# A change to a kernel

A Trainium2 kernel in raw Bass. Each change is traced through the code before it is run; then its result is given, and at the end why.

## The inputs

From the reference program:

~~~python
kernel_name = 'mk_flamingo_gated_d1_seqx_r8_492b33'
~~~

The reference program's inputs, by name, type and shape:

~~~text
x: float32 [16, 100, 128]
ctx_768: float32 [16, 1444, 96]
g_xattn: float32 [1]
g_ffn: float32 [1]
L0_xattn_w_q: float32 [128, 1024]
L0_xattn_w_k: float32 [96, 1024]
L0_xattn_w_v: float32 [96, 1024]
L0_xattn_w_o: float32 [1024, 128]
L0_xattn_b_o: float32 [128]
L0_ffn_norm1_w: float32 [128]
L0_ffn_norm2_w: float32 [128]
L0_ffn_wq: float32 [128, 128]
L0_ffn_wk: float32 [128, 128]
L0_ffn_wv: float32 [128, 128]
L0_ffn_wo: float32 [128, 128]
L0_ffn_router_w: float32 [128, 8]
L0_ffn_sh_gate: float32 [128, 256]
L0_ffn_sh_up: float32 [128, 256]
L0_ffn_sh_down: float32 [256, 128]
L0_ffn_e_gate: float32 [8, 128, 256]
L0_ffn_e_up: float32 [8, 128, 256]
L0_ffn_e_down: float32 [8, 256, 128]
~~~

## The kernel

This version passes the check below. Parts that the changes do not touch are left out, as marked.

~~~python
from contextlib import ExitStack
from math import log
import concourse.bass as bass
from concourse import mybir
F32 = mybir.dt.float32
F16 = mybir.dt.float16
ALU = mybir.AluOpType
ACT = mybir.ActivationFunctionType
AX = mybir.AxisListType
LN_EPS = 1e-5
RMS_EPS = 1e-6
P = 128
def flamingo_kernel(nc, x, ctx, g_xattn, g_ffn, w_q, w_k, w_v, w_o, b_o, norm1_w, norm2_w,
                    wq, wk, wv, wo, router_w, sh_gate, sh_up, sh_down, e_gate, e_up, e_down, out):
    B, S, D = x.shape
    KV, C = ctx.shape[1:]
    DH = 64
    H = w_q.shape[1] // DH
    DS = D // H
    E, _, F = e_gate.shape
    NF = F // P
    FULL = KV // P
    REM = KV - FULL * P
    CH = FULL + 1
    HALF = H // 2
    GW = 4 * S
    ROWS = H * S
    UNITS = 2 * CH
    RT = -(-ROWS // P)
    MW = 512
    MP = -(-KV // MW)
    SHIFT = 10 * log(2.0) * DH ** 0.5
    YB = [(0, 1, 2), (3, 4, 5), (6, 7)]
    YW = D + 1
    plan = {i: [] for i in range(UNITS)}
    for n, i in enumerate((3, 4, 5)):
        plan[i].append(("y1", n))
    for n, i in enumerate((15, 16, 17)):
        plan[i].append(("y0", n))
    plan[5].append(("ln", 0))
    plan[6].append(("xf", 0))
    for n, i in enumerate((7, 8, 9, 10, 11, 12, 13, 14, 15, 16, 18, 19, 20, 22)):
        plan[i].append(("f", n))
    plan[20].append(("rs", 0))
    plan[21].append(("h2", 0))
    for n, i in enumerate((2, 2, 3)):
        plan[i].append(("t", n))
    for n, i in enumerate((3, 4, 4, 5)):
        plan[i].append(("q", n))
    NPU = RT * MP
    for n in range(NPU):
        plan[6 + n * 16 // NPU].append(("p", n))
    plan[22].append(("m", 0))
    PREP = [("t", n) for n in range(3)] + [("q", n) for n in range(4)] + \
           [("p", n) for n in range(NPU)] + [("m", 0)]
    LAST = [("y1", n) for n in range(3)] + [("ln", 0), ("xf", 0)] + [("f", n) for n in range(13)] + \
           [("rs", 0), ("h2", 0), ("f", 13)]
    NO_BANK = ("ln", "xf", "rs", "h2")
    KINDS_FIRST = ("y0", "t", "q", "p", "m")
    KINDS_LAST = ("y0", "y1", "f") + NO_BANK
    flat = [u for i in range(UNITS) for u in plan[i] if u[0] not in NO_BANK]
    A = len(flat)
    A_FIRST = sum(u[0] in KINDS_FIRST for u in flat)
    A_LAST = sum(u[0] in KINDS_LAST for u in flat)
    AT_FIRST = len(PREP)
    AT_LOOP = AT_FIRST + A_FIRST
    END = AT_LOOP + A * (B - 2) + A_LAST
    TOTAL = END + sum(u[0] not in NO_BANK for u in LAST)
    def numbered(units):
        k, at = 0, {}
        for u in units:
            at[u] = k
            k += u[0] not in NO_BANK
        return at
    def steps(kind):
        kinds = {"first": KINDS_FIRST, "last": KINDS_LAST}.get(kind)
        by_place = [[u for u in plan[i] if kinds is None or u[0] in kinds] for i in range(UNITS)]
        at = numbered([u for us in by_place for u in us])
        thirds = [[us[len(us) * k // 3:len(us) * (k + 1) // 3] for k in range(3)] for us in by_place]
        return thirds, at
    def aux_base(b, kind):
        return {"prep": 0, "first": AT_FIRST, "end": END}.get(kind, None if isinstance(b, str) else (b - 1) * A + AT_LOOP)
    ODD = {"prep": 0, "first": AT_FIRST % 2, "odd": AT_LOOP % 2, "even": (AT_LOOP + A) % 2,
           "last": (AT_LOOP + A * (B - 2)) % 2, "end": END % 2}
    def batch_of(unit, b):
        return b + {"t": 1, "q": 1, "p": 1, "m": 1, "y0": 0}.get(unit[0], -1)
    F_STEPS = ["stats", "aggr", "xf", "h", "qT", "v", "mx0", "mx1", "mx2", "mx3", "rc",
               "stats2", "aggr2", "h2"]
    NFS = len(F_STEPS)
    P_STEPS = ["var+eps", "rstd", "rstd2", "ms", "ms+eps", "r", "rr", "mean2", "ms2", "ms2+eps", "r2"]
    NPS = len(P_STEPS)
    SET_POOL = ["-1/2", "zero ident", "ident", "zero ident16", "ident16", "lnr", "Nh right", "Nh below",
# ... lines 93 to 95 left out
    SET_DVE = ["sum", "mean", "centred", "square", "sumsq", "lnvar", "xln", "bot", "wqT", "wkT", "wvT",
               "xlnT0", "xlnT1", "Mh0", "Mh1", "Nh0", "Nh1", "xlnT2", "xlnT3", "x1"]
    SET_PE = ["wqT", "wkT", "wvT", "xlnT0", "xlnT1", "Mh", "Nh", "xlnT2", "xlnT3"]
    Y_STEPS = 8
    EU = (E + 1) * NF
    with ExitStack() as stack:
        def sb(name, shape, dt=F32):
            return stack.enter_context(nc.sbuf_tensor(name, shape, dt))
        def sem(name):
            return stack.enter_context(nc.semaphore(name))
# ... lines 106 to 139 left out
        xf = sb("xf", [S, D])
# ... lines 141 to 147 left out
        pT = sb("pT", [S, 4, GW])
# ... lines 149 to 160 left out
        bo = sb("bo", [S, D])
        psum = stack.enter_context(nc.psum_tensor("psum", [P, 8, 512], F32))
        ACCB, AUXB = 4, 6
        names = ["w_in", "e_in", "set_pool", "set_dve", "set_act", "set_pe",
                 "ctx_in", "row_in", "split", "scores", "probs_hi", "probs_lo", "pv", "acc_out",
                 "aux_full", "aux_free", "hi_out", "max_step", "y_step", "f_step", "pool_step",
                 "exp_out", "logit_full", "top", "gu_full", "silu_out", "hid", "down_full", "sum2",
                 "fin", "out_done"]
        sm = {n: sem(n) for n in names}
        w_in, e_in, set_pool, set_dve, set_act, set_pe = (sm[n] for n in names[:6])
        ctx_in, row_in, split, scores, probs_hi, probs_lo, pv, acc_out = (sm[n] for n in names[6:14])
        aux_full, aux_free, hi_out, max_step, y_step, f_step, pool_step = (sm[n] for n in names[14:21])
        exp_out, logit_full, top, gu_full, silu_out, hid, down_full, sum2, fin, out_done = \
            (sm[n] for n in names[21:])
        def f_at(c, name):
            return c * NFS + (F_STEPS.index(name) + 1)
        def p_at(c, name):
            return c * NPS + (P_STEPS.index(name) + 1)
        def pcol(name):
            k = P_STEPS.index(name)
            return ps[:, k:k + 1]
        def set_wait(eng, signal, order, name):
            eng.wait_ge(signal, order.index(name) + 1)
        def wait_apart(eng, signal, value):
            if not isinstance(value, int):
                value = eng.to_reg(value)
                eng.wait_ge(w_in, 16)
            eng.wait_ge(signal, value)
        def batches(eng, body):
            body(0, "first", 0)
            with eng.Fori(0, (B - 2) // 2) as r:
                body(r * 2 + 1, "odd", 1)
                body(r * 2 + 2, "even", 0)
            body(B - 1, "last", 1)
        def groups(eng, body):
            body(0)
            with eng.Fori(1, B // 4) as q:
                body(q)
        def wait_past(eng, signal, value):
            if not (isinstance(value, int) and value == 0):
                eng.wait_ge(signal, value)
        def run_aux(aux, units, b, kind, parity):
            at = {"prep": numbered(PREP), "end": numbered(LAST)}.get(kind) or steps(kind)[1]
            base = aux_base(b, kind)
            for u in units:
                on = 0 if kind == "prep" else batch_of(u, b)
                near = 0 if kind == "prep" else batch_of(u, 0)
                aux(base + at[u], (ODD[kind] + at[u]) % 2, u, on, (parity + near) % 2,
                    lambda other: base + at[other])
        def cut(q, n):
            return slice(q * n, q * n + n) if isinstance(q, int) else bass.ds(q * n, n)
        def tok(b):
            return slice(b * S, b * S + S) if isinstance(b, int) else bass.ds(b * S, S)
        def bat(b, n=1):
            return slice(b, b + n) if isinstance(b, int) else bass.ds(b, n)
        def kc(j):
            m = P if j < FULL else REM
            return slice(j * P, j * P + m), m
        def rows_of(t):
            return min(P, ROWS - t * P)
        NSPLIT = 4
        W_LOADS, E_LOADS = 13, 2 * 2 + E + 1 + 2
        T_SUB, T_D = 2, 2 + 3 + E + 11 + 1
# ... lines 224 to 248 left out
        def _(sp):
            def load(dst, src, signal=w_in):
                sp.dma_start(dst, src).then_inc(signal, 16)
            def load_ctx(b):
                sp.dma_start(ctx_nat[:, 0:FULL, :], ctx[bat(b), 0:FULL * P, :].rearrange(
                    "b (p j) c -> p (b j) c", j=FULL)).then_inc(ctx_in, 16)
                sp.dma_start(ctx_nat[0:REM, FULL, :], ctx[bat(b), FULL * P:KV, :].rearrange(
                    "b r c -> (b r) c")).then_inc(ctx_in, 16)
            def send_row(b, parity, seq):
                sp.wait_ge(aux_free, seq + 1)
                sp.dma_start(qk_hi[parity][C:C + 1, 0:(RT - 1) * P], mrow[0:RT - 1, :]).then_inc(row_in, 16)
                sp.dma_start(qk_hi[parity][C:C + 1, (RT - 1) * P:ROWS],
                             mrow[RT - 1:RT, 0:rows_of(RT - 1)]).then_inc(row_in, 16)
            load(x1[:, :, :], x.rearrange("b s d -> s b d"))
            load_ctx(0)
            load(wq_nat, w_q)
# ... lines 265 to 275 left out
            for dst, many, one in ((wg, e_gate, sh_gate), (wu, e_up, sh_up)):
                load(dst[:, 0:E, :], many.rearrange("e d f -> d e f"), e_in)
                load(dst[:, E, :], one, e_in)
            for e in range(E):
                load(wd[:, e, :, :], e_down[e].rearrange("(a p) d -> p a d", p=P), e_in)
            load(wd[:, E, :, :], sh_down.rearrange("(a p) d -> p a d", p=P), e_in)
            send_row(0, 0, len(PREP) - 1)
            def body(b, kind, parity):
                if kind == "last":
                    return
                sp.wait_ge(hi_out, b * 7 + 3)
                sp.wait_ge(split, (b + 1) * NSPLIT)
                load_ctx(b + 1)
                if kind != "first":
                    sp.wait_ge(scores, b * UNITS)
                send_row(b + 1, 1 - parity, aux_base(b, kind) + steps(kind)[1][("m", 0)])
            batches(sp, body)
            for q in range(4):
                sp.wait_ge(fin, q + 1)
                sp.dma_start(out[4 * q:4 * q + 4].rearrange("b s d -> s b d"),
                             sqb[:, 4 * q:4 * q + 4, :]).then_inc(out_done, 16)
            sp.wait_ge(out_done, 64)
        @block.gpsimd
        def _(pool):
            g = nc.gpsimd
            def step(name, ins):
                ins.then_inc(set_pool, 1)
                set_wait(pool, set_pool, SET_POOL, name)
            def select(t, base, pattern, cm, op, fill):
                return g.affine_select(out=t[:, :], in_=t[:, :], compare_op=op, fill=fill, base=base,
                                       pattern=pattern, channel_multiplier=cm)
# ... lines 307 to 326 left out
            def split_ctx(b, kind, parity):
                wait_apart(pool, ctx_in, (b + 1) * 32)
                if kind not in ("prep", "first"):
                    wait_apart(pool, pv, (b - 1) * UNITS)
                for n, (r, js) in enumerate(((P, slice(0, FULL)), (REM, slice(FULL, CH)))):
                    g.tensor_copy(c_hi[parity][0:r, js, 0:C], ctx_nat[0:r, js, :]).then_inc(split, 1)
                    pool.wait_ge(split, b * NSPLIT + (2 * n + 1))
                    g.tensor_tensor(c_lo[parity][0:r, js, 0:C], ctx_nat[0:r, js, :],
                                    c_hi[parity][0:r, js, 0:C], ALU.subtract).then_inc(split, 1)
            def small(c, name, ins):
                ins.then_inc(pool_step, 1)
                wait_apart(pool, pool_step, p_at(c, name))
# ... lines 339 to 357 left out
            for name, w in (("wg", wg[:, :, :]), ("wu", wu[:, :, :]), ("rw", rw[:, :])):
                step(name, g.tensor_scalar(w, w, n2[:, 0:1], None, ALU.mult))
            def body(b, kind, parity):
                if kind != "last":
                    split_ctx(b + 1, kind, 1 - parity)
                if kind != "first":
                    norms(b - 1)
# ... lines 365 to 367 left out
        def _(pe):
# ... lines 369 to 406 left out
            def score_unit(b, parity, i):
# ... lines 408 to 424 left out
                t.then_inc(scores, 1)
            def pv_unit(b, parity, i, between=lambda: None):
                j = i % CH
                m = kc(j)[1]
                pe.wait_ge(probs_lo, b * UNITS + (i + 1))
                if i == 0:
                    pe.wait_ge(split, (b + 1) * NSPLIT)
                if j == 0 and not (isinstance(b, int) and b == 0 and i == 0):
                    pe.wait_ge(acc_out, b * 2 + i // CH)
                outs = [psum[:, ACCB + k, 0:GW] for k in range(2)]
                for w, p in ((c_hi, p_hi), (c_hi, p_lo), (c_lo, p_hi)):
                    for k in range(2):
                        t = mm(outs[k], w[parity][0:m, j, :], p[0:m, i % 3, k, :],
                               start=(j == 0 and w is c_hi and p is p_hi), stop=(j == CH - 1 and w is c_lo))
                    if w is c_hi and p is p_lo:
                        between()
                t.then_inc(pv, 1)
            def aux(seq, par, unit, b, parity, before):
                kind, n = unit
                if kind in NO_BANK:
                    return
                if not (isinstance(seq, int) and seq < 2):
                    pe.wait_ge(aux_free, seq - 1)
                bank = psum[:, AUXB + par, :]
                if kind == "t":
                    if n == 0:
                        pe.wait_ge(ctx_in, (b + 1) * 32)
                    for k in range(4):
                        m = kc(4 * n + k)[1]
                        t = tr(bank[0:C, k * P:k * P + m], ctx_nat[0:m, 4 * n + k, :], ident[0:m, 0:m])
                elif kind == "q":
                    for k in range(4):
                        t = mm(bank[0:C, k * S:(k + 1) * S], Mh[:, 4 * n + k, :], xlnT[:, tok(b)],
                               start=True, stop=True)
                elif kind == "p":
                    rt, part = divmod(n, MP)
                    if n == 0:
                        pe.wait_ge(aux_free, seq)
                    r = rows_of(rt)
                    w = min(MW, KV - part * MW)
                    t = mm(bank[0:r, 0:w], qk_hi[parity][0:C, rt * P:rt * P + r],
                           cT_hi[parity][0:C, part * MW:part * MW + w], start=True, stop=True)
                elif kind == "m":
                    pe.wait_ge(max_step, (b + 1) * 2)
# ... lines 469 to 474 left out
                        t = mm(bank[0:S, k * YW:(k + 1) * YW], acc_sb[half][:, h // 4, (h % 4) * S:(h % 4 + 1) * S],
                               Nh[:, half * HALF + h, :], start=True, stop=True)
                elif n == 0:
                    pe.wait_ge(f_step, f_at(b, "h"))
                    t = tr(bank[:, 0:S], hn[:, :], ident[0:S, 0:S])
                elif n == 1:
                    pe.wait_ge(aux_free, before(("f", 0)) + 1)
                    mm(bank[:, 0:S], sw[:, 0, :], hT[:, :], start=True, stop=True)
                    mm(bank[:, P:P + S], sw[:, 1, :], hT[:, :], start=True, stop=True)
                    t = mm(bank[0:S, 2 * P:3 * P], hT[:, :], sw[:, 2, :], start=True, stop=True)
                elif n < 6:
                    if n == 2:
                        pe.wait_ge(aux_free, before(("f", 1)) + 1)
                    t = mm(bank[0:S, 0:GW], qT[:, :], kbd[:, 4 * (n - 2):4 * (n - 1), :].rearrange("p a s -> p (a s)"),
                           start=True, stop=True)
                elif n < 10:
                    pe.wait_ge(exp_out, b * 4 + (n - 5))
                    for k in range(4):
                        t = tr(bank[0:S, k * S:(k + 1) * S], ex[:, n - 6, k, :], ident[0:S, 0:S])
                elif n == 10:
                    pe.wait_ge(aux_free, before(("f", 9)) + 1)
                    for h in range(H):
                        t = mm(bank[0:S, h * (DS + 1):(h + 1) * (DS + 1)], pT[:, h // 4, (h % 4) * S:(h % 4 + 1) * S],
                               v9[:, h, :], start=True, stop=True)
                elif n == 11:
                    pe.wait_ge(aux_free, before(("f", 10)) + 1)
                    t = tr(bank[:, 0:S], sctx[:, :, :].rearrange("p h d -> p (h d)"), ident[0:S, 0:S])
                elif n == 12:
                    pe.wait_ge(aux_free, before(("f", 11)) + 1)
                    t = mm(bank[0:S, 0:D], sctxT[:, :], sw[:, 3, :], start=True, stop=True)
                else:
                    pe.wait_ge(f_step, f_at(b, "h2"))
                    t = tr(bank[:, 0:S], hn2[:, :], ident[0:S, 0:S])
                t.then_inc(aux_full, 1)
            run_aux(aux, PREP, 0, "prep", 0)
            def body(b, kind, parity):
                for i in range(UNITS):
                    score_unit(b, parity, i)
                    one, two, three = steps(kind)[0][i]
                    run_aux(aux, one, b, kind, parity)
                    def middle():
                        run_aux(aux, two, b, kind, parity)
                    if i >= 2:
                        pv_unit(b, parity, i - 2, middle)
                    elif kind != "first":
                        pv_unit(b - 1, 1 - parity, UNITS - 2 + i, middle)
                    else:
                        middle()
                    run_aux(aux, three, b, kind, parity)
            batches(pe, body)
            for i in (UNITS - 2, UNITS - 1):
                pv_unit(B - 1, 1, i)
            run_aux(aux, LAST, B, "end", 0)
            pe.wait_ge(aux_free, TOTAL)
            set_wait(pe, set_pool, SET_POOL, "rw")
            for b in range(B):
                t = mm(psum[0:S, ACCB + 1, b * E:(b + 1) * E], h2T[:, tok(b)], rw[:, :], start=True, stop=True)
            t.then_inc(logit_full, 1)
            def gate_up(q, n):
                e, f = divmod(n, NF)
                wait_past(pe, hid, q * EU + max(n - 1, 0))
                for k, w in enumerate((wg, wu)):
                    t = mm(psum[:, 2 * (n % 2) + k, 0:GW], w[:, e, f * P:(f + 1) * P], h2T[:, cut(q, GW)],
                           start=True, stop=True)
                t.then_inc(gu_full, 1)
            def down(q, n):
                e, f = divmod(n, NF)
                pe.wait_ge(hid, q * EU + (n + 1))
                if f == 0 and e >= 2:
                    pe.wait_ge(sum2, q * 4 * (E + 1) + 4 * (e - 1))
                elif f == 0:
                    wait_past(pe, sum2, q * 4 * (E + 1))
                for k in range(4):
                    t = mm(psum[0:S, AUXB + e % 2, k * D:(k + 1) * D], hidden[:, n % 3, k * S:(k + 1) * S],
                           wd[:, e, f, :], start=(f == 0 and k == 0), stop=(f == NF - 1 and k == 3),
                           skip_group_check=True)
                t.then_inc(down_full, 1)
            def group(q):
                for n in range(EU + 2):
                    if n < EU:
                        gate_up(q, n)
                    if n >= 2:
                        down(q, n - 2)
            groups(pe, group)
        @block.scalar
        def _(act):
            a = nc.scalar.activation
            act.wait_ge(w_in, 16 * W_LOADS)
            a(tx[:, :], gx[:, :], ACT.Tanh).then_inc(set_act, 1)
            a(tf[:, :], gf[:, :], ACT.Tanh).then_inc(set_act, 1)
            def evac_hi(seq, par, unit, parity):
                kind, n = unit
                act.wait_ge(aux_full, seq + 1)
                if kind == "t":
                    w = min(512, KV - 512 * n)
                    a(cT_hi[parity][0:C, 512 * n:512 * n + w], psum[0:C, AUXB + par, 0:w], ACT.Copy).then_inc(hi_out, 1)
                else:
                    a(qk_hi[parity][0:C, GW * n:GW * (n + 1)], psum[0:C, AUXB + par, 0:GW], ACT.Copy).then_inc(hi_out, 1)
            def probs(b, i):
                m = kc(i % CH)[1]
                act.wait_ge(scores, b * UNITS + (i + 1))
                if not (isinstance(b, int) and b == 0 and i < 3):
                    act.wait_ge(probs_lo, b * UNITS + (i - 2))
                    act.wait_ge(pv, b * UNITS + (i - 2))
                src = psum[0:m, 2 * (i % 2):2 * (i % 2) + 2, 0:GW]
                a(p32[0:m, i % 3, :, :], src, ACT.Exp, scale=DH ** -0.5)
                a(p_hi[0:m, i % 3, :, :], src, ACT.Exp, scale=DH ** -0.5).then_inc(probs_hi, 1)
            def acc_evac(b, half):
                act.wait_ge(pv, b * UNITS + (half + 1) * CH)
                a(acc_sb[half][:, :, :], psum[0:C + 1, ACCB:ACCB + 2, 0:GW], ACT.Copy).then_inc(acc_out, 1)
            def self_exp(seq, c, g):
                act.wait_ge(aux_free, seq + 1)
                a(ex[:, g, :, :], ex[:, g, :, :], ACT.Exp, scale=DS ** -0.5).then_inc(exp_out, 1)
            def aux(seq, par, unit, b, parity, before):
                if unit[0] in ("t", "q"):
                    evac_hi(seq, par, unit, parity)
                elif unit[0] == "f" and 2 <= unit[1] < 6:
                    self_exp(seq, b, unit[1] - 2)
            run_aux(aux, PREP, 0, "prep", 0)
            def body(b, kind, parity):
                for i in range(UNITS):
                    probs(b, i)
                    if i == 2 and kind not in ("first", "last"):
                        act.wait_ge(scores, b * UNITS)
                    for third in steps(kind)[0][i]:
                        run_aux(aux, third, b, kind, parity)
                    if i == 1 and kind != "first":
                        acc_evac(b - 1, 1)
                    if i == CH + 1:
                        acc_evac(b, 0)
            batches(act, body)
            acc_evac(B - 1, 1)
            run_aux(aux, LAST, B, "end", 0)
            act.wait_ge(top, T_SUB)
            a(rt_p[:, :, :], rt_p[:, :, :], ACT.Exp).then_inc(silu_out, 1)
            act.wait_ge(top, T_D)
            a(rt_e[:, :], rt_e[:, :], ACT.Exp).then_inc(silu_out, 1)
            def group(q):
                for n in range(EU):
                    act.wait_ge(gu_full, q * EU + (n + 1))
                    wait_past(act, hid, q * EU + max(n - 2, 0))
                    a(silu[:, n % 3, :], psum[:, 2 * (n % 2), 0:GW], ACT.Silu).then_inc(silu_out, 1)
            groups(act, group)
        @block.vector
        def _(dve):
            v = nc.vector
            tt, ts, stt, cp = v.tensor_tensor, v.tensor_scalar, v.scalar_tensor_tensor, v.tensor_copy
            def step(name, ins, wait=True):
                ins.then_inc(set_dve, 1)
                if wait:
                    set_wait(dve, set_dve, SET_DVE, name)
            def per_token(t):
                return t.unsqueeze(2).broadcast_to([S, B, D])
            dve.wait_ge(w_in, 16 * W_LOADS)
            step("sum", v.tensor_reduce(lnsum[:, :], x1[:, :, :], AX.X, ALU.add))
# ... lines 630 to 666 left out
            def probs_rest(b, i):
                m = kc(i % CH)[1]
                dve.wait_ge(probs_hi, b * UNITS + (i + 1))
                if not (isinstance(b, int) and b == 0 and i < 3):
                    dve.wait_ge(pv, b * UNITS + (i - 2))
                tt(p_lo[0:m, i % 3, :, :], p32[0:m, i % 3, :, :], p_hi[0:m, i % 3, :, :],
                   ALU.subtract).then_inc(probs_lo, 1)
            def f_inc(ins, c, name, wait=False):
                ins.then_inc(f_step, 1)
                if wait:
                    wait_apart(dve, f_step, f_at(c, name))
            def aux(seq, par, unit, b, parity, before):
                kind, n = unit
                bank = psum[:, AUXB + par, :]
                if kind == "ln":
                    wait_apart(dve, aux_free, seq)
                    f_inc(v.bn_stats(stats[:, :], x1[:, bat(b), :]), b, "stats", True)
                    f_inc(v.bn_aggr(aggr[:, :], stats[:, :]), b, "aggr", True)
                    return
                if kind == "xf":
                    dve.wait_ge(pool_step, p_at(b, "rr"))
                    f_inc(ts(xf[:, :], x1[:, bat(b), :].squeeze(1), aggr[:, 0:1], pcol("rstd"),
                             ALU.subtract, ALU.mult), b, "xf")
                    f_inc(ts(hn[:, :], x1[:, bat(b), :].squeeze(1), aggr[:, 0:1], pcol("rr"),
                             ALU.subtract, ALU.mult), b, "h", True)
                    return
                if kind == "rs":
                    wait_apart(dve, aux_free, seq)
                    f_inc(v.bn_stats(stats2[:, :], x2[:, bat(b), :]), b, "stats2", True)
                    f_inc(v.bn_aggr(aggr2[:, :], stats2[:, :]), b, "aggr2", True)
                    return
                if kind == "h2":
                    dve.wait_ge(pool_step, p_at(b, "r2"))
                    f_inc(ts(hn2[:, :], x2[:, bat(b), :].squeeze(1), pcol("r2"), None, ALU.mult), b, "h2")
                    return
                if kind in ("t", "q"):
# ... lines 703 to 706 left out
                        w = cols.stop - cols.start
                    else:
                        w = GW
                        hi, lo = (t[parity][0:C, GW * n:GW * (n + 1)] for t in (qk_hi, qk_lo))
                    tt(lo, bank[0:C, 0:w], hi, ALU.subtract).then_inc(aux_free, 1)
                    return
                dve.wait_ge(aux_full, seq + 1)
                if kind == "p":
                    rt, part = divmod(n, MP)
                    w = min(MW, KV - part * MW)
                    r = rows_of(rt)
                    v.tensor_reduce(mx[0:r, rt, part:part + 1], bank[0:r, 0:w], AX.X, ALU.max)\
                        .then_inc(aux_free, 1)
                    if n == NPU - 1:
                        dve.wait_ge(aux_free, seq + 1)
                        v.tensor_reduce(mx_row[:, :], mx[:, :, :], AX.X, ALU.max).then_inc(max_step, 1)
                        dve.wait_ge(max_step, b * 2 + 1)
                        ts(mneg[:, :], mx_row[:, :], -1.0, SHIFT, ALU.mult, ALU.add).then_inc(max_step, 1)
                elif kind == "m":
                    if not (isinstance(b, int) and b == 0):
                        dve.wait_ge(row_in, b * 32)
                    cp(mrow[:, :], bank[0:RT, 0:P // 2].bitcast(F16)).then_inc(aux_free, 1)
                elif kind in ("y0", "y1"):
                    half = int(kind[1])
                    at = half * Y_STEPS + sum(len(YB[k]) for k in range(n)) + 1
                    nh = len(YB[n])
                    heads = bank[0:S, 0:nh * YW].rearrange("p (k w) -> p k w", w=YW)
                    xb = x1[:, bat(b), :].squeeze(1)
                    dve.wait_ge(aux_free, seq)
                    v.reciprocal(y_rc[:, 0:nh], heads[:, :, D]).then_inc(y_step, 1)
                    for k in range(nh):
                        dve.wait_ge(y_step, b * (2 * Y_STEPS) + (at + k))
                        stt(xb, heads[:, k, 0:D], y_rc[:, k:k + 1], xb, ALU.mult, ALU.add)\
                            .then_inc(y_step if k < nh - 1 else aux_free, 1)
                elif n == 0:
                    cp(hT[:, :], bank[:, 0:S]).then_inc(aux_free, 1)
                elif n == 1:
                    f_inc(cp(qT[:, :], bank[:, 0:S]), b, "qT")
                    f_inc(cp(v9[:, :, 0:DS], bank[0:S, 2 * P:3 * P].rearrange("p (h d) -> p h d", d=DS)), b, "v")
                    tt(kbd[:, :, :], bank[:, P:P + S].unsqueeze(1).broadcast_to([P, H, S]),
                       head_mask[:, :].unsqueeze(2).broadcast_to([P, H, S]), ALU.mult).then_inc(aux_free, 1)
                elif n < 6:
                    g = n - 2
                    sc = bank[0:S, 0:GW].rearrange("p (k s) -> p k s", s=S)
                    f_inc(v.tensor_reduce(mx4[:, g, :], sc, AX.X, ALU.max), b, f"mx{g}", True)
                    tt(ex[:, g, :, :], sc, mx4[:, g, :].unsqueeze(2).broadcast_to([S, 4, S]),
                       ALU.subtract).then_inc(aux_free, 1)
                elif n < 10:
                    cp(pT[:, n - 6, :], bank[0:S, 0:GW]).then_inc(aux_free, 1)
                elif n == 10:
                    o9 = bank[0:S, 0:H * (DS + 1)].rearrange("p (h d) -> p h d", d=DS + 1)
                    f_inc(v.reciprocal(s_rc[:, :], o9[:, :, DS]), b, "rc", True)
                    tt(sctx[:, :, :], o9[:, :, 0:DS], s_rc[:, :].unsqueeze(2).broadcast_to([S, H, DS]),
                       ALU.mult).then_inc(aux_free, 1)
                elif n == 11:
                    cp(sctxT[:, :], bank[:, 0:S]).then_inc(aux_free, 1)
                elif n == 12:
                    tt(x2[:, bat(b), :].squeeze(1), bank[0:S, 0:D], xf[:, :], ALU.add).then_inc(aux_free, 1)
                else:
                    cp(h2T[:, tok(b)], bank[:, 0:S]).then_inc(aux_free, 1)
            run_aux(aux, PREP, 0, "prep", 0)
            def body(b, kind, parity):
                for i in range(UNITS):
                    one, two, three = steps(kind)[0][i]
                    run_aux(aux, one, b, kind, parity)
                    if i:
                        probs_rest(b, i - 1)
                    elif kind != "first":
                        probs_rest(b - 1, UNITS - 1)
                    run_aux(aux, two, b, kind, parity)
                    run_aux(aux, three, b, kind, parity)
# ... lines 778 to 781 left out
            def link(ins):
                count[0] += 1
                ins.then_inc(top, 1)
                dve.wait_ge(top, count[0])
            def be(t):
                return t.unsqueeze(2).broadcast_to([S, B, E])
            logits = psum[0:S, ACCB + 1, 0:B * E].rearrange("p (b e) -> p b e", e=E)
            dve.wait_ge(logit_full, 1)
            link(v.tensor_reduce(rt_m[:, :], logits, AX.X, ALU.max))
            link(tt(rt_p[:, :, :], logits, be(rt_m[:, :]), ALU.subtract))
            assert count[0] == T_SUB
            dve.wait_ge(silu_out, 1)
            link(v.tensor_reduce(rt_m[:, :], rt_p[:, :, :], AX.X, ALU.add))
            link(v.reciprocal(rt_m[:, :], rt_m[:, :]))
# ... lines 796 to 807 left out
            assert count[0] == T_D, count[0]
            dve.wait_ge(silu_out, 2)
            link(ts(rt_a[:, :], rt_e[:, :], 1.0, None, ALU.add))
            link(v.reciprocal(rt_a[:, :], rt_a[:, :]))
# ... lines 812 to 816 left out
            def hidden_unit(q, n):
                dve.wait_ge(silu_out, q * EU + (n + 3))
                wait_past(dve, down_full, q * EU + max(n - 2, 0))
                tt(hidden[:, n % 3, :], silu[:, n % 3, :], psum[:, 2 * (n % 2) + 1, 0:GW], ALU.mult).then_inc(hid, 1)
            def add_expert(q, e):
                dve.wait_ge(down_full, q * EU + NF * (e + 1))
                if e:
                    dve.wait_ge(sum2, q * 4 * (E + 1) + 4 * e)
                for k in range(4):
                    xb = x2[:, bat(q * 4 + k), :].squeeze(1)
                    w = comb[:, bat(q * 4 + k), e]
                    stt(xb, psum[0:S, AUXB + e % 2, k * D:(k + 1) * D], w, xb, ALU.mult, ALU.add).then_inc(sum2, 1)
            def group(q):
                for n in range(EU):
                    hidden_unit(q, n)
                    if n >= 3 and n % 2 == 1:
                        add_expert(q, (n - 3) // 2)
                add_expert(q, E)
                dve.wait_ge(sum2, (q + 1) * 4 * (E + 1))
                four = cut(q, 4)
                stt(sqb[:, four, :], x2[:, four, :], tf[0:S, 0:1], x1[:, four, :], ALU.mult, ALU.add).then_inc(fin, 1)
            groups(dve, group)
_INS = ["x", "ctx_768", "g_xattn", "g_ffn", "L0_xattn_w_q", "L0_xattn_w_k", "L0_xattn_w_v", "L0_xattn_w_o",
# ... lines 840 to 842 left out
_OUTS = [((16, 100, 128), "float32")]
def kernel(**inputs):
# ... lines 845 to 850 left out
    for name in _INS:
        a = _np.ascontiguousarray(inputs[name])
        arrays[f"in_{name}_dram"] = a
        args.append(nc.dram_tensor(f"in_{name}_dram", a.shape, _mybir.dt.from_np(a.dtype), kind="ExternalInput").ap())
    for i, (shape, dtype) in enumerate(_OUTS):
        dt = _mybir.dt.from_np(_np.dtype(dtype))
        args.append(nc.dram_tensor(f"out_{i}_dram", shape, dt, kind="ExternalOutput").ap())
# ... lines 858 to 861 left out
~~~

## The check

Each version is built for the chip and then run in the instruction-level simulator with its race detector on. The run must end, and the outputs must be finite and agree with the reference within bounds. A version can fail by a data race, a semaphore race, a deadlock, NaN or inf, wrong values, a read of memory that it has not written, or a refusal by the build. The simulator fills memory that was never written with NaN and refuses most reads of bytes that still belong to an earlier tile.

## Change 1, to the kernel above

~~~diff
--- before.py
+++ after.py
@@ -33,23 +33,34 @@
     YB = [(0, 1, 2), (3, 4, 5), (6, 7)]
     YW = D + 1
     plan = {i: [] for i in range(UNITS)}
+    for n, i in enumerate((0, 0, 1)):
+        plan[i].append(("t", n))
+    for n, i in enumerate((1, 1, 2, 2)):
+        plan[i].append(("q", n))
     for n, i in enumerate((3, 4, 5)):
         plan[i].append(("y1", n))
     for n, i in enumerate((15, 16, 17)):
         plan[i].append(("y0", n))
     plan[5].append(("ln", 0))
     plan[6].append(("xf", 0))
-    for n, i in enumerate((7, 8, 9, 10, 11, 12, 13, 14, 15, 16, 18, 19, 20, 22)):
+    for n, i in enumerate((7, 8, 9, 10, 11, 12, 13, 13, 14, 14, 18, 19, 20, 22)):
         plan[i].append(("f", n))
     plan[20].append(("rs", 0))
     plan[21].append(("h2", 0))
-    for n, i in enumerate((2, 2, 3)):
-        plan[i].append(("t", n))
-    for n, i in enumerate((3, 4, 4, 5)):
-        plan[i].append(("q", n))
     NPU = RT * MP
+    F_LOAD = {0: .3, 1: 2.1, 6: 0, 7: 0, 8: 0, 9: 0, 10: .6, 11: .3, 12: .3, 13: .3}
+    LOAD = {"t": .7, "q": .6, "y0": .9, "y1": .9, "ln": .5, "xf": .4, "rs": .5, "h2": .2}
+    load = {i: sum(F_LOAD.get(u[1], 1.1) if u[0] == "f" else LOAD[u[0]] for u in plan[i]) for i in plan}
+    share = {i: 0 for i in range(3, 22)}
     for n in range(NPU):
-        plan[6 + n * 16 // NPU].append(("p", n))
+        i = min(share, key=lambda i: (load[i], i))
+        share[i] += 1
+        load[i] += .6
+    n = 0
+    for i in share:
+        for _ in range(share[i]):
+            plan[i].append(("p", n))
+            n += 1
     plan[22].append(("m", 0))
     PREP = [("t", n) for n in range(3)] + [("q", n) for n in range(4)] + \
            [("p", n) for n in range(NPU)] + [("m", 0)]
@@ -66,11 +77,14 @@
     AT_LOOP = AT_FIRST + A_FIRST
     END = AT_LOOP + A * (B - 2) + A_LAST
     TOTAL = END + sum(u[0] not in NO_BANK for u in LAST)
+    def by_act(u):
+        return u[0] == "f" and 6 <= u[1] < 10
     def numbered(units):
-        k, at = 0, {}
+        k, free, at = 0, 0, {}
         for u in units:
-            at[u] = k
+            at[u] = k, free
             k += u[0] not in NO_BANK
+            free += u[0] not in NO_BANK and not by_act(u)
         return at
     def steps(kind):
         kinds = {"first": KINDS_FIRST, "last": KINDS_LAST}.get(kind)
@@ -79,7 +93,8 @@
         thirds = [[us[len(us) * k // 3:len(us) * (k + 1) // 3] for k in range(3)] for us in by_place]
         return thirds, at
     def aux_base(b, kind):
-        return {"prep": 0, "first": AT_FIRST, "end": END}.get(kind, None if isinstance(b, str) else (b - 1) * A + AT_LOOP)
+        fixed = {"prep": (0, 0), "first": (AT_FIRST, AT_FIRST), "end": (END, END - 4 * (B - 2) - 4)}
+        return fixed.get(kind) or ((b - 1) * A + AT_LOOP, (b - 1) * (A - 4) + AT_LOOP)
     ODD = {"prep": 0, "first": AT_FIRST % 2, "odd": AT_LOOP % 2, "even": (AT_LOOP + A) % 2,
            "last": (AT_LOOP + A * (B - 2)) % 2, "end": END % 2}
     def batch_of(unit, b):
@@ -164,13 +179,13 @@
         names = ["w_in", "e_in", "set_pool", "set_dve", "set_act", "set_pe",
                  "ctx_in", "row_in", "split", "scores", "probs_hi", "probs_lo", "pv", "acc_out",
                  "aux_full", "aux_free", "hi_out", "max_step", "y_step", "f_step", "pool_step",
-                 "exp_out", "logit_full", "top", "gu_full", "silu_out", "hid", "down_full", "sum2",
+                 "exp_out", "pt_out", "logit_full", "top", "gu_full", "silu_out", "hid", "down_full", "sum2",
                  "fin", "out_done"]
         sm = {n: sem(n) for n in names}
         w_in, e_in, set_pool, set_dve, set_act, set_pe = (sm[n] for n in names[:6])
         ctx_in, row_in, split, scores, probs_hi, probs_lo, pv, acc_out = (sm[n] for n in names[6:14])
         aux_full, aux_free, hi_out, max_step, y_step, f_step, pool_step = (sm[n] for n in names[14:21])
-        exp_out, logit_full, top, gu_full, silu_out, hid, down_full, sum2, fin, out_done = \
+        exp_out, pt_out, logit_full, top, gu_full, silu_out, hid, down_full, sum2, fin, out_done = \
             (sm[n] for n in names[21:])
         def f_at(c, name):
             return c * NFS + (F_STEPS.index(name) + 1)
@@ -202,11 +217,17 @@
         def run_aux(aux, units, b, kind, parity):
             at = {"prep": numbered(PREP), "end": numbered(LAST)}.get(kind) or steps(kind)[1]
             base = aux_base(b, kind)
+            order = [u for u in at if u[0] not in NO_BANK]
             for u in units:
                 on = 0 if kind == "prep" else batch_of(u, b)
                 near = 0 if kind == "prep" else batch_of(u, 0)
-                aux(base + at[u], (ODD[kind] + at[u]) % 2, u, on, (parity + near) % 2,
-                    lambda other: base + at[other])
+                k, free = at[u]
+                last = order[k - 2] if k >= 2 else None
+                last_free = at[last][1] + 1 if last else k - 1
+                aux(base[0] + k, base[1] + free, (ODD[kind] + k) % 2, u, on, (parity + near) % 2,
+                    lambda other: base[1] + at[other][1] + 1,
+                    (pt_out, batch_of(last, b) * 4 + (last[1] - 5)) if last and by_act(last)
+                    else (aux_free, base[1] + last_free))
         def cut(q, n):
             return slice(q * n, q * n + n) if isinstance(q, int) else bass.ds(q * n, n)
         def tok(b):
@@ -254,8 +275,8 @@
                     "b (p j) c -> p (b j) c", j=FULL)).then_inc(ctx_in, 16)
                 sp.dma_start(ctx_nat[0:REM, FULL, :], ctx[bat(b), FULL * P:KV, :].rearrange(
                     "b r c -> (b r) c")).then_inc(ctx_in, 16)
-            def send_row(b, parity, seq):
-                sp.wait_ge(aux_free, seq + 1)
+            def send_row(b, parity, free):
+                sp.wait_ge(aux_free, free + 1)
                 sp.dma_start(qk_hi[parity][C:C + 1, 0:(RT - 1) * P], mrow[0:RT - 1, :]).then_inc(row_in, 16)
                 sp.dma_start(qk_hi[parity][C:C + 1, (RT - 1) * P:ROWS],
                              mrow[RT - 1:RT, 0:rows_of(RT - 1)]).then_inc(row_in, 16)
@@ -279,17 +300,25 @@
             for e in range(E):
                 load(wd[:, e, :, :], e_down[e].rearrange("(a p) d -> p a d", p=P), e_in)
             load(wd[:, E, :, :], sh_down.rearrange("(a p) d -> p a d", p=P), e_in)
-            send_row(0, 0, len(PREP) - 1)
-            def body(b, kind, parity):
-                if kind == "last":
-                    return
+            def load_after(b):
                 sp.wait_ge(hi_out, b * 7 + 3)
                 sp.wait_ge(split, (b + 1) * NSPLIT)
                 load_ctx(b + 1)
+            def row_of(b, kind, parity):
                 if kind != "first":
                     sp.wait_ge(scores, b * UNITS)
-                send_row(b + 1, 1 - parity, aux_base(b, kind) + steps(kind)[1][("m", 0)])
-            batches(sp, body)
+                send_row(b + 1, 1 - parity, aux_base(b, kind)[1] + steps(kind)[1][("m", 0)][1])
+            load_after(0)
+            send_row(0, 0, len(PREP) - 1)
+            load_after(1)
+            row_of(0, "first", 0)
+            with sp.Fori(0, (B - 4) // 2) as r:
+                for b, kind, parity in ((r * 2 + 1, "odd", 1), (r * 2 + 2, "even", 0)):
+                    load_after(b + 1)
+                    row_of(b, kind, parity)
+            load_after(B - 2)
+            row_of(B - 3, "odd", 1)
+            row_of(B - 2, "even", 0)
             for q in range(4):
                 sp.wait_ge(fin, q + 1)
                 sp.dma_start(out[4 * q:4 * q + 4].rearrange("b s d -> s b d"),
@@ -439,12 +468,12 @@
                     if w is c_hi and p is p_lo:
                         between()
                 t.then_inc(pv, 1)
-            def aux(seq, par, unit, b, parity, before):
+            def aux(seq, free, par, unit, b, parity, out_of, last):
                 kind, n = unit
                 if kind in NO_BANK:
                     return
                 if not (isinstance(seq, int) and seq < 2):
-                    pe.wait_ge(aux_free, seq - 1)
+                    pe.wait_ge(*last)
                 bank = psum[:, AUXB + par, :]
                 if kind == "t":
                     if n == 0:
@@ -459,7 +488,7 @@
                 elif kind == "p":
                     rt, part = divmod(n, MP)
                     if n == 0:
-                        pe.wait_ge(aux_free, seq)
+                        pe.wait_ge(aux_free, free)
                     r = rows_of(rt)
                     w = min(MW, KV - part * MW)
                     t = mm(bank[0:r, 0:w], qk_hi[parity][0:C, rt * P:rt * P + r],
@@ -478,13 +507,13 @@
                     pe.wait_ge(f_step, f_at(b, "h"))
                     t = tr(bank[:, 0:S], hn[:, :], ident[0:S, 0:S])
                 elif n == 1:
-                    pe.wait_ge(aux_free, before(("f", 0)) + 1)
+                    pe.wait_ge(aux_free, out_of(("f", 0)))
                     mm(bank[:, 0:S], sw[:, 0, :], hT[:, :], start=True, stop=True)
                     mm(bank[:, P:P + S], sw[:, 1, :], hT[:, :], start=True, stop=True)
                     t = mm(bank[0:S, 2 * P:3 * P], hT[:, :], sw[:, 2, :], start=True, stop=True)
                 elif n < 6:
                     if n == 2:
-                        pe.wait_ge(aux_free, before(("f", 1)) + 1)
+                        pe.wait_ge(aux_free, out_of(("f", 1)))
                     t = mm(bank[0:S, 0:GW], qT[:, :], kbd[:, 4 * (n - 2):4 * (n - 1), :].rearrange("p a s -> p (a s)"),
                            start=True, stop=True)
                 elif n < 10:
@@ -492,15 +521,15 @@
                     for k in range(4):
                         t = tr(bank[0:S, k * S:(k + 1) * S], ex[:, n - 6, k, :], ident[0:S, 0:S])
                 elif n == 10:
-                    pe.wait_ge(aux_free, before(("f", 9)) + 1)
+                    pe.wait_ge(pt_out, b * 4 + 4)
                     for h in range(H):
                         t = mm(bank[0:S, h * (DS + 1):(h + 1) * (DS + 1)], pT[:, h // 4, (h % 4) * S:(h % 4 + 1) * S],
                                v9[:, h, :], start=True, stop=True)
                 elif n == 11:
-                    pe.wait_ge(aux_free, before(("f", 10)) + 1)
+                    pe.wait_ge(aux_free, out_of(("f", 10)))
                     t = tr(bank[:, 0:S], sctx[:, :, :].rearrange("p h d -> p (h d)"), ident[0:S, 0:S])
                 elif n == 12:
-                    pe.wait_ge(aux_free, before(("f", 11)) + 1)
+                    pe.wait_ge(aux_free, out_of(("f", 11)))
                     t = mm(bank[0:S, 0:D], sctxT[:, :], sw[:, 3, :], start=True, stop=True)
                 else:
                     pe.wait_ge(f_step, f_at(b, "h2"))
@@ -525,7 +554,7 @@
             for i in (UNITS - 2, UNITS - 1):
                 pv_unit(B - 1, 1, i)
             run_aux(aux, LAST, B, "end", 0)
-            pe.wait_ge(aux_free, TOTAL)
+            pe.wait_ge(aux_free, TOTAL - 4 * (B - 1) - 4)
             set_wait(pe, set_pool, SET_POOL, "rw")
             for b in range(B):
                 t = mm(psum[0:S, ACCB + 1, b * E:(b + 1) * E], h2T[:, tok(b)], rw[:, :], start=True, stop=True)
@@ -582,14 +611,17 @@
             def acc_evac(b, half):
                 act.wait_ge(pv, b * UNITS + (half + 1) * CH)
                 a(acc_sb[half][:, :, :], psum[0:C + 1, ACCB:ACCB + 2, 0:GW], ACT.Copy).then_inc(acc_out, 1)
-            def self_exp(seq, c, g):
-                act.wait_ge(aux_free, seq + 1)
+            def self_exp(free, c, g):
+                act.wait_ge(aux_free, free + 1)
                 a(ex[:, g, :, :], ex[:, g, :, :], ACT.Exp, scale=DS ** -0.5).then_inc(exp_out, 1)
-            def aux(seq, par, unit, b, parity, before):
+            def aux(seq, free, par, unit, b, parity, out_of, last):
                 if unit[0] in ("t", "q"):
                     evac_hi(seq, par, unit, parity)
                 elif unit[0] == "f" and 2 <= unit[1] < 6:
-                    self_exp(seq, b, unit[1] - 2)
+                    self_exp(free, b, unit[1] - 2)
+                elif by_act(unit):
+                    act.wait_ge(aux_full, seq + 1)
+                    a(pT[:, unit[1] - 6, :], psum[0:S, AUXB + par, 0:GW], ACT.Copy).then_inc(pt_out, 1)
             run_aux(aux, PREP, 0, "prep", 0)
             def body(b, kind, parity):
                 for i in range(UNITS):
@@ -675,11 +707,11 @@
                 ins.then_inc(f_step, 1)
                 if wait:
                     wait_apart(dve, f_step, f_at(c, name))
-            def aux(seq, par, unit, b, parity, before):
+            def aux(seq, free, par, unit, b, parity, out_of, last):
                 kind, n = unit
                 bank = psum[:, AUXB + par, :]
                 if kind == "ln":
-                    wait_apart(dve, aux_free, seq)
+                    wait_apart(dve, aux_free, free)
                     f_inc(v.bn_stats(stats[:, :], x1[:, bat(b), :]), b, "stats", True)
                     f_inc(v.bn_aggr(aggr[:, :], stats[:, :]), b, "aggr", True)
                     return
@@ -691,7 +723,7 @@
                              ALU.subtract, ALU.mult), b, "h", True)
                     return
                 if kind == "rs":
-                    wait_apart(dve, aux_free, seq)
+                    wait_apart(dve, aux_free, free)
                     f_inc(v.bn_stats(stats2[:, :], x2[:, bat(b), :]), b, "stats2", True)
                     f_inc(v.bn_aggr(aggr2[:, :], stats2[:, :]), b, "aggr2", True)
                     return
@@ -710,6 +742,8 @@
                         hi, lo = (t[parity][0:C, GW * n:GW * (n + 1)] for t in (qk_hi, qk_lo))
                     tt(lo, bank[0:C, 0:w], hi, ALU.subtract).then_inc(aux_free, 1)
                     return
+                if by_act(unit):
+                    return
                 dve.wait_ge(aux_full, seq + 1)
                 if kind == "p":
                     rt, part = divmod(n, MP)
@@ -718,7 +752,7 @@
                     v.tensor_reduce(mx[0:r, rt, part:part + 1], bank[0:r, 0:w], AX.X, ALU.max)\
                         .then_inc(aux_free, 1)
                     if n == NPU - 1:
-                        dve.wait_ge(aux_free, seq + 1)
+                        dve.wait_ge(aux_free, free + 1)
                         v.tensor_reduce(mx_row[:, :], mx[:, :, :], AX.X, ALU.max).then_inc(max_step, 1)
                         dve.wait_ge(max_step, b * 2 + 1)
                         ts(mneg[:, :], mx_row[:, :], -1.0, SHIFT, ALU.mult, ALU.add).then_inc(max_step, 1)
@@ -732,7 +766,7 @@
                     nh = len(YB[n])
                     heads = bank[0:S, 0:nh * YW].rearrange("p (k w) -> p k w", w=YW)
                     xb = x1[:, bat(b), :].squeeze(1)
-                    dve.wait_ge(aux_free, seq)
+                    dve.wait_ge(aux_free, free)
                     v.reciprocal(y_rc[:, 0:nh], heads[:, :, D]).then_inc(y_step, 1)
                     for k in range(nh):
                         dve.wait_ge(y_step, b * (2 * Y_STEPS) + (at + k))
@@ -751,8 +785,6 @@
                     f_inc(v.tensor_reduce(mx4[:, g, :], sc, AX.X, ALU.max), b, f"mx{g}", True)
                     tt(ex[:, g, :, :], sc, mx4[:, g, :].unsqueeze(2).broadcast_to([S, 4, S]),
                        ALU.subtract).then_inc(aux_free, 1)
-                elif n < 10:
-                    cp(pT[:, n - 6, :], bank[0:S, 0:GW]).then_inc(aux_free, 1)
                 elif n == 10:
                     o9 = bank[0:S, 0:H * (DS + 1)].rearrange("p (h d) -> p h d", d=DS + 1)
                     f_inc(v.reciprocal(s_rc[:, :], o9[:, :, DS]), b, "rc", True)
~~~

### Trace

1. Hunks in order.
 - `plan`: `t` moves from places 2,2,3 to 0,0,1. `q` moves from 3,4,4,5 to 1,1,2,2. `f7..f9` land at 13,14,14. The 39 `p` units are spread by load over places 3 to 21.
 - `by_act`, `numbered`, `aux_base`: each unit gets two numbers, one for `aux_full` and one for `aux_free`, which skips f6..f9.
 - New semaphore `pt_out`.
 - `run_aux`: passes `free`, `out_of` and `last`, a (semaphore, value) pair for bank AUXB+par.
 - SP: `ctx_nat` loads are issued ahead of the row sends, and the loop is re-peeled.
 - PE: waits use the new numbers; f10 waits on `pt_out`.
 - ACT copies f6..f9 from PSUM into `pT`; DVE drops that copy.
 - DVE waits use `free`.

2. Sizes. S=100, B=16 and H=16 give GW=400, ROWS=1600, RT=13. Three `t` units of four chunks imply CH=12, so UNITS=24 and MP=3. NPU=39. `LOAD` has no `m` or `p` key, but both are appended after the sum. `p` numbers rise with place, so p38 is at 21 or earlier and m stays at 22.

3. Do the totals of `aux_free` agree? f units are absent from PREP and from body "first", so AT_LOOP serves both counts. Middle bodies 1..14 each hold four ACT units, hence `(b - 1) * (A - 4) + AT_LOOP`. Body "last" adds four: 14*4+4=60, and `END - 4 * (B - 2) - 4` is END-60. LAST adds four more: 64, and `TOTAL - 4 * (B - 1) - 4` is TOTAL-64. They agree.

4. Bank reuse inside a body. `order[k - 2]` is the previous user of the same parity. A DVE user gives `at[last][1] + 1`, exactly its increment. An ACT user gives `batch_of(last, b) * 4 + (last[1] - 5)`: for f6 in body b, (b-1)*4+1, the first copy of that batch. In "end", b=16 gives batch 15 and 61. Correct.

5. Bank reuse across bodies. For k=0 and k=1 the value is base[1]-1 and base[1]. That is right only if the last two units before the boundary are not ACT units. Middle bodies end f13, m; "first" and PREP end p38, m; "last" ends f12, f13. All free through DVE. The first two units of PREP skip the wait by `seq < 2`.

6. Who writes and reads `pT`? ACT waits `aux_full, seq + 1`, copies bank [0:100, 0:400] and raises `pt_out`. PE f10 waits `pt_out, b * 4 + 4`, all four copies. Overwrite by the next batch: its f6 `aux_full` is raised by PE after the previous f10, whose own last matmul incremented the same semaphore; the Trainium skill's tensor-engine page says matmuls complete in program order. Closed. ACT may read PSUM by the PSUM page, and the output is SBUF.

7. Can ACT collide with DVE or PE on a bank? During an f6 copy, DVE returns at `if by_act(unit): return`; its next unit uses the other bank or comes after a PE write that waited for `pt_out`. No overlap.

8. Early `t`: does ACT overwrite `cT_hi[1-parity]` while scores of b-1 read it? ACT at place 0 runs `probs(b, 0)` first, waiting `scores, b * UNITS + 1`; every score of b-1 is counted below that. The old `if i == 2` wait is late but not needed, and q0, q1 at place 1 are behind the same wait. DVE lo halves read `hi`; their wait lines are partly left out, as are those of `score_unit`, and the change leaves them alone. The hi_out order t0,t1,t2,q0..q3 is unchanged. `p0` on PE waits `aux_free, free`, covering every q.

9. SP trips. load_after(0) loads ctx 1, send_row(0), load_after(1) loads ctx 2, row_of(0) sends row 1. Loop r=0: b=1 loads ctx 3 and sends row 2; b=2 loads ctx 4 and sends row 3. Loop r=5: b=11 and 12 load ctx 13 and 14 and send rows 12 and 13. The tail loads ctx 15 and sends rows 14 and 15. All 16 of each, and parities match odd 13, even 14.

10. Does an early load overwrite `ctx_nat` in use? `load_after(b)` waits hi_out b*7+3, after all three transposes of b, and split (b+1)*4, after all Pool reads. Both readers had passed their ctx_in wait, so loads never share an open count. With the DMA page's warning, 32 per batch is full completion of both DMAs before the next pair starts.

11. Deadlock at the start: load_after(0) now stands before send_row(0). It needs prep t copies and split 4, which waits only for ctx_in 32 among printed waits; neither needs row 0. load_after(1) needs hi_out 10 and split 8: t units of body 0 at places 0 and 1, and ctx 1. Body 0 has row 0 by then. No cycle.

12. Deadlock in a middle body b. PE place 0: score 0, pv 22 of b-1 with t0 in the middle, then t1. t0 needs ctx b+1, loaded by load_after(b); that needs Pool's split of b, released when pv reaches (b-1)*24, early in body b-1. t1 needs m of body b-1, freed by DVE at place 22.
 ACT place 1 `probs(b, 1)` needs pv b*24-1, given at PE place 0. Then t2, q0, q1, then `acc_evac(b - 1, 1)`. PE q0 waits for t1, q1 for t2; DVE runs t2 before `probs_rest(b, 0)`, and t2 needs ACT only. PE pv 0 at place 2 needs acc_out b*2, which comes after q1's copy; q1 was issued at place 1. y1 at place 3 follows the accumulator copy. No cycle.

13. Places 13 and 14. self_exp for f2..f5 is at 9..12, before f6 on ACT. ACT place 13 waits for f6, f7; PE issues them around pv 11, which needs probs_lo b*24+12, done at DVE place 12. ACT then does `acc_evac(b, 0)`, and pv 12 at PE place 14 sees it. f8, f9 follow likewise.

14. DVE chains. `ln` waits `free` after y1's third unit in place 5, so x1 is complete. `rs` follows f12 at place 20. Besides `aux_full`, `y0` and `y1` wait for DVE's own earlier increments only. `self_exp` waits free+1, the DVE subtract. p38 waits free+1 before reading `mx`, covering all 39 reductions. Units skipped by DVE raise no `aux_free`, and no remaining printed wait counts them.

15. Left-out lines: the y/m part of PE `aux`, four lines of DVE t/q, `score_unit`, `norms`. The change does not touch them; a use of the old `before` or seq numbering there cannot be excluded from the printed lines, but nothing printed shows one. More distinct loop expressions are waited on; the Trainium skill does not say what register limit applies.

16. Weighing. No printed wait comes out low or unreachable. The riskiest new access is ACT's early overwrite of `cT_hi`/`qk_hi`, closed by `act.wait_ge(scores, b * UNITS + (i + 1))` at i=0; next is ACT's read of the aux bank, closed by the `pt_out` pair in `run_aux`. The forecast is a pass.

Verdict before the run: it passes the check (chance of passing: 85 in 100).

### Result

The version passed the check.

## Why change 1 passed

A near version deadlocked:

~~~text
DeadlockException: Deadlock detected!
simulate(): machine quiescent with 14 timeline(s) still parked — deadlock:
  Core 0: PE waits for ACT, ACT waits for PE.
  The program has branches, so an instruction said to be still to come may never run.
  Core 0: PE is stuck at I-1611 (Matmult, kernel.py:495): pt_out (Sem122) is 2 and must be >= 9. ACT I-3954 (Activation, kernel.py:625) adds 1 on each pass of its loop, and ACT is stuck in that loop at I-3960; 15 more instructions would add to it.
[cut]
~~~

From that version to this one:

~~~diff
--- before.py
+++ after.py
@@ -227,5 +227,6 @@
                 aux(base[0] + k, base[1] + free, (ODD[kind] + k) % 2, u, on, (parity + near) % 2,
                     lambda other: base[1] + at[other][1] + 1,
-                    last if last and by_act(last) else base[1] + last_free)
+                    (pt_out, batch_of(last, b) * 4 + (last[1] - 5)) if last and by_act(last)
+                    else (aux_free, base[1] + last_free))
         def cut(q, n):
             return slice(q * n, q * n + n) if isinstance(q, int) else bass.ds(q * n, n)
@@ -472,8 +473,6 @@
                 if kind in NO_BANK:
                     return
-                if isinstance(last, tuple):
-                    pe.wait_ge(pt_out, b * 4 + (last[1] - 5))
-                elif not (isinstance(seq, int) and seq < 2):
-                    pe.wait_ge(aux_free, last)
+                if not (isinstance(seq, int) and seq < 2):
+                    pe.wait_ge(*last)
                 bank = psum[:, AUXB + par, :]
                 if kind == "t":
~~~

The easiest place to break was PE's reuse of a bank last emptied by ACT. Once f6..f9 raise `pt_out`, the wait needs the batch of the previous user, not that of the unit about to write. `run_aux` supplies it: `(pt_out, batch_of(last, b) * 4 + (last[1] - 5))`, and PE waits with `pe.wait_ge(*last)`.

The near version computed `b * 4 + (last[1] - 5)` inside PE's `aux`, where `b` is already the current unit's batch. By `batch_of`, a p unit in body 1 has batch 2, while f6 there has batch 0. A p unit two bank uses after f6 therefore asked for 2*4+1 = 9; the right value is 0*4+1 = 1. The message shows `pt_out` at 2 with 9 required: f6 and f7 were copied, and the correct wait would have been met. That the blocked unit is a p unit is likely: the message gives a Matmult at kernel.py:495, and a y0 unit in body 1 could ask for at most 8. PE cannot pass, ACT waits for PE, and the copies still to come lie behind it.

The deciding rule comes from the code: count and unit must use the same batch. Bank reuse across bodies holds because the last two bank users before each boundary are freed by DVE.

The trace in hindsight. The forecast was right. Step 4 decided it: it evaluated the pair with `batch_of(last, b)` and got the first copy of the batch in a middle body and 61 in "end", which recount correctly. Step 5 covers the two units that have no `last` in their body. Step 4 did not work through a p unit after f6, the case where the two batches differ by 2, and step 16 ranked this wait second. The pass settles, for the simulator, the doubts of step 15 about left-out uses of the old numbering and about registers, and the left-out lo-half waits in step 8; those rested on unseen lines. It settles nothing about the chip.

To carry over. When some users of a rotating PSUM bank move to another engine and semaphore, compute each reuse wait from the previous user's own batch and index, and test it where the next unit belongs to a different batch.
